# A change to a kernel

A Trainium2 kernel in Tile. Each change is traced through the code before it is run; then its result is given, and at the end why.

## The inputs

From the reference program:

~~~python
kernel_name = 'mk_macaron_d1_jaxref_r8_122c66'
~~~

The reference program's inputs, by name, type and shape:

~~~text
L0_attn_x: float32 [4, 512, 512]
L0_attn_Wq: float32 [512, 4096]
L0_attn_Wk: float32 [512, 1024]
L0_attn_Wv: float32 [512, 1024]
L0_attn_Wo: float32 [4096, 512]
L0_attn_bo: float32 [512]
L0_ffn_Wq: float32 [64, 512]
L0_ffn_Wr: float32 [48, 64]
L0_ffn_aux_keys: float32 [128, 64]
L0_ffn_aux_values: float32 [128, 512]
L0_ffn_Wvd: float32 [32, 512]
L0_ffn_Wvu: float32 [512, 32]
L0_ffn_Wu1: float32 [128, 512]
L0_ffn_bu1: float32 [128]
L0_ffn_Wu2: float32 [1, 128]
L0_ffn_bu2: float32 [1]
L0_ffn_gate_w1: float32 []
L0_ffn_gate_bias: float32 []
L0_ffn_log_rel: float32 [128]
~~~

## The kernel

This version passes the check below.

~~~python
import math
from contextlib import ExitStack
import numpy as np
import concourse.bass as bass
import concourse.tile as tile
from concourse import mybir
from concourse.masks import make_identity
from concourse._compat import with_exitstack
F32 = mybir.dt.float32
F32R = mybir.dt.float32r
AF = mybir.ActivationFunctionType
ALU = mybir.AluOpType
AX = mybir.AxisListType
P = 128
B, T, C = 4, 512, 512
H, G, D = 32, 8, 128
REP = H // G
NT = B * T // P
TPB = T // P
NCH = C // P
BOT, RDIM, NSLOT, VB = 64, 48, 128, 32
EPS = 1e-5
NEG = -3.0e38
BIG = 3.0e38
GELU_C = 2.0 * math.sqrt(2.0 / math.pi)
QK = D ** -0.5
@with_exitstack
def block_kernel(ctx: ExitStack, tc: tile.TileContext, a: dict, out: bass.AP):
    nc = tc.nc
    V, S, PL, PE, SY = nc.vector, nc.scalar, nc.gpsimd, nc.tensor, nc.sync
    cp = ctx.enter_context(tc.tile_pool(name="cp", bufs=1))
    sp = ctx.enter_context(tc.tile_pool(name="sp", bufs=2))
    pp = ctx.enter_context(tc.tile_pool(name="pp", bufs=2, space=bass.MemoryType.PSUM))
    dp = ctx.enter_context(tc.tile_pool(name="dp", bufs=1, space=bass.MemoryType.DRAM))
    S.preload_act_table_set("natural_log_exp_and_others")
    def ps(tag, bufs, name):
        return pp.tile([P, 512], F32, tag=tag, bufs=bufs, name=name)
    def ps_proj(name):
        return ps("pj", 2, name)
    def ps_t(name):
        return ps("pt", 2, name)
    def const(name, shape, src=None, dt=F32):
        t = cp.tile(shape, dt, tag=name, name=name)
        if src is not None:
            SY.dma_start(t, src)
        return t
    acc = {}
    def acc_tile(t):
        acc[t] = sp.tile([P, C], F32, tag="acc", bufs=10, name=f"acc{t}")
        return acc[t]
    x_ap = a["x"]
    def xrow(ap, t):
        return ap[t * P : (t + 1) * P, :]
    ident = const("ident", [P, P])
    make_identity(nc, ident)
    mv1 = const("mv1", [P, NT, 2])
    negm1 = const("negm1", [P, NT])
    r1 = const("r1", [P, NT])
    nv1 = const("nv1", [P, NT])
    ln1 = const("ln1", [P, NT])
    gt1 = const("gt1", [P, NT])
    mv3 = const("mv3", [P, NT, 2])
    r3 = const("r3", [P, NT])
    nv3 = const("nv3", [P, NT])
    ln3 = const("ln3", [P, NT])
    gt3 = const("gt3", [P, NT])
    def bn(x_tile, mv):
        st = sp.tile([P, 6], F32, tag="st6", bufs=3, name="st6")
        V.bn_stats(st, x_tile)
        V.bn_aggr(mv, st)
    def rstd(var, mean, r, negm, k):
        ve = sp.tile([P, k], F32, tag="ve", bufs=2, name="ve")
        y = sp.tile([P, k], F32, tag="yy", bufs=2, name="yy")
        w = sp.tile([P, k], F32, tag="yw", bufs=2, name="yw")
        V.tensor_scalar_add(ve, var, EPS)
        S.activation(y, ve, AF.Ln)
        S.activation(y, y, AF.Exp, scale=-0.5)
        V.tensor_mul(w, y, y)
        V.tensor_mul(w, w, ve)
        V.tensor_scalar(w, w, -0.5, 1.5, ALU.mult, ALU.add)
        V.tensor_mul(r, y, w)
        V.tensor_scalar_mul(negm, mean, -1.0)
    for t in range(NT):
        xt = acc_tile(t) if t < 2 * TPB else sp.tile([P, C], F32, tag="xl", bufs=2, name=f"xs{t}")
        SY.dma_start(xt, xrow(x_ap, t))
        bn(xt, mv1[:, t, :])
        if t % 4 == 3:
            s = slice(t - 3, t + 1)
            rstd(mv1[:, s, 1], mv1[:, s, 0], r1[:, s], negm1[:, s], 4)
    fw = const("fw", [P, NCH, 192], a["fw"])
    wr = const("wr", [RDIM, BOT], a["wr"])
    wrt = const("wrt", [BOT, RDIM], a["wrt"])
    kt = const("kt", [BOT, NSLOT], a["kt"])
    lr = const("lr", [P, NSLOT], a["lr"].partition_broadcast(P))
    bu1 = const("bu1", [P, P], a["bu1"].partition_broadcast(P))
    wu2 = const("wu2", [P, P], a["wu2"].partition_broadcast(P))
    nbu2 = const("nbu2", [P, 1], a["bu2"].partition_broadcast(P))
    ngw1 = const("ngw1", [P, 1], a["gw1"].partition_broadcast(P))
    ngb = const("ngb", [P, 1], a["gb"].partition_broadcast(P))
    bo = const("bo", [P, C], a["bo"].partition_broadcast(P))
    cos = const("cos", [P, T], a["cos"])
    sin = const("sin", [P, T], a["sin"])
    mask = const("mask", [P, T], a["mask"])
    for c_ in (nbu2, ngw1, ngb):
        V.tensor_scalar_mul(c_, c_, -1.0)
    ones = const("ones", [P, P])
    V.memset(ones, 1.0 / (B * T))
    gm = const("gm", [BOT, 2 * NSLOT])
    p0 = ps_t("p_rk")
    PE.matmul(p0[:RDIM, :NSLOT], wrt, kt, start=True, stop=True)
    rkt = sp.tile([P, NSLOT], F32, tag="fs0", bufs=2, name="rkt")
    V.tensor_copy(rkt[:RDIM], p0[:RDIM, :NSLOT])
    p1 = ps_t("p_g")
    PE.matmul(p1[:BOT, :NSLOT], wr, rkt[:RDIM], start=True, stop=True)
    V.tensor_scalar_mul(gm[:, :NSLOT], p1[:BOT, :NSLOT], 1.0 / math.sqrt(RDIM))
    V.tensor_scalar_mul(gm[:, NSLOT:], kt, 1.0 / math.sqrt(BOT))
    avt = sp.tile([P, NCH, P], F32, tag="wraw", bufs=2, name="avt")
    wvd = sp.tile([P, NCH, P], F32, tag="wraw", bufs=2, name="wvd")
    SY.dma_start(avt, a["avt"])
    SY.dma_start(wvd, a["wvd"])
    v2 = const("v2", [P, P])
    p2 = ps_t("p_v2")
    for c in range(NCH):
        PE.matmul(p2[:, :P], avt[:, c, :], wvd[:, c, :], start=(c == 0), stop=(c == NCH - 1))
    V.tensor_copy(v2, p2[:, :P])
    wvu = sp.tile([P, C], F32, tag="wraw", bufs=2, name="wvu")
    SY.dma_start(wvu, a["wvu"])
    ws = const("ws", [P, C], None, F32R)
    V.tensor_scalar_mul(wvu, wvu, 0.5)
    V.tensor_copy(ws, wvu)
    for q in (32, 96):
        V.tensor_sub(ws[q : q + 32], wvu[q : q + 32], ws[q : q + 32].bitcast(F32))
    zst = {}
    def ffn_front(t, xt, negm, r, lcol, zpersist):
        h = sp.tile([P, C], F32, tag="h", bufs=2, name=f"h{t}")
        PL.tensor_scalar(h, xt, negm, r, ALU.add, ALU.mult)
        pt = ps_t(f"pht{t}")
        for c in range(NCH):
            PE.transpose(pt[:, c * P : (c + 1) * P], h[:, c * P : (c + 1) * P], ident)
        ht = sp.tile([P, NCH, P], F32, tag="ht", bufs=1, name=f"ht{t}")
        S.copy(ht.rearrange("p c t -> p (c t)"), pt)
        V.scalar_tensor_tensor(xt, h, 0.5, xt, ALU.mult, ALU.add)
        pj = ps_proj(f"pfp{t}")
        for c in range(NCH):
            PE.matmul(pj[:, :192], ht[:, c, :], fw[:, c, :], start=(c == 0), stop=(c == NCH - 1))
        q = sp.tile([P, BOT], F32, tag="fq", bufs=1, name=f"fq{t}")
        S.copy(q, pj[:, :BOT])
        xg = sp.tile([P, P], F32, tag="xg", bufs=2, name=f"xg{t}")
        V.tensor_add(xg, pj[:, BOT:192], bu1)
        pq = ps_t(f"pq{t}")
        PE.transpose(pq[:BOT, :P], q, ident)
        qt = sp.tile([BOT, P], F32, tag="fqt", bufs=1, name=f"fqt{t}")
        S.copy(qt, pq[:BOT, :P])
        pr = ps_t(f"pr{t}")
        PE.matmul(pr[:, : 2 * NSLOT], qt, gm, start=True, stop=True)
        ra = sp.tile([P, 2, NSLOT], F32, tag="ra", bufs=2, name=f"ra{t}")
        V.tensor_add(
            ra,
            pr[:, : 2 * NSLOT].rearrange("p (a n) -> p a n", a=2),
            lr.unsqueeze(1).broadcast_to([P, 2, NSLOT]),
        )
        m8 = sp.tile([P, 8], F32, tag="m8", bufs=2, name=f"m8{t}")
        rp = sp.tile([P, NSLOT], F32, tag="fs0", bufs=2, name=f"rp{t}")
        V.max(m8, ra[:, 0, :])
        V.match_replace(rp, m8, ra[:, 0, :], NEG)
        V.tensor_tensor(rp, rp, ra[:, 0, :], ALU.is_equal)
        V.scalar_tensor_tensor(rp, rp, NEG, ra[:, 1, :], ALU.mult, ALU.add)
        mx = sp.tile([P, 1], F32, tag="mx", bufs=3, name=f"mx{t}")
        V.tensor_reduce(mx, rp, AX.X, ALU.max, negate=True)
        l = sp.tile([P, 1], F32, tag="fl", bufs=3, name=f"fl{t}")
        S.activation(rp, rp, AF.Exp, bias=mx, accum_out=l)
        V.reciprocal(l, l)
        V.tensor_scalar_mul(rp, rp, l)
        pw = ps_t(f"pw{t}")
        PE.transpose(pw[:, :P], rp, ident)
        wt = sp.tile([P, P], F32, tag="wt", bufs=1, name=f"wt{t}")
        S.copy(wt, pw[:, :P])
        pz = ps_t(f"pz{t}")
        PE.matmul(pz[:, :P], v2, wt, start=True, stop=True)
        if zpersist and t >= 2 * TPB:
            z = cp.tile([P, P], F32R, tag=f"z{t}", name=f"z{t}")
        else:
            z = sp.tile([P, P], F32R, tag="zt", bufs=4, name=f"zt{t}")
        S.copy(z, pz[:, :P])
        V.tensor_sub(z[64:128], pz[64:128, :P], z[64:128].bitcast(F32))
        zst[t] = z
        if zpersist and t < 2 * TPB:
            SY.dma_start(xrow(z_d, t), z.bitcast(F32))
        g1 = sp.tile([P, P], F32, tag="g1", bufs=2, name=f"g1{t}")
        S.activation(g1, xg, AF.Square)
        PL.tensor_scalar(g1, g1, 0.044715, 1.0, ALU.mult, ALU.add)
        PL.tensor_mul(g1, g1, xg)
        PL.tensor_scalar(g1, g1, BIG, -54.0, ALU.min, ALU.max)
        S.activation(g1, g1, AF.Exp, scale=-GELU_C)
        PL.tensor_mul(xg, xg, wu2)
        V.tensor_scalar_add(g1, g1, 1.0)
        V.reciprocal(g1, g1)
        g2 = sp.tile([P, P], F32, tag="g2", bufs=1, name=f"g2{t}")
        V.tensor_tensor_reduce(
            out=g2, in0=g1, in1=xg, scale=1.0, scalar=0.0, op0=ALU.mult, op1=ALU.add, accum_out=lcol
        )
    def logvar(var, r, nv):
        vh = sp.tile([P, NT], F32, tag="lv0", bufs=1, name="vh")
        w = sp.tile([P, NT], F32, tag="lv1", bufs=1, name="lvw")
        d = sp.tile([P, NT], F32, tag="lv2", bufs=1, name="lvd")
        e = sp.tile([P, NT], F32, tag="lv3", bufs=1, name="lve")
        V.tensor_mul(vh, r, r)
        V.tensor_mul(vh, vh, var)
        V.tensor_scalar_add(w, vh, 1.0)
        V.tensor_scalar_add(d, w, -1.0)
        S.activation(w, w, AF.Ln)
        V.tensor_scalar(e, d, 0.0, None, ALU.is_equal)
        V.tensor_scalar_max(d, d, 1e-30)
        V.reciprocal(d, d)
        V.tensor_mul(d, d, w)
        V.tensor_add(d, d, e)
        V.tensor_mul(d, d, vh)
        s = sp.tile([P, 1], F32, tag="lvs", bufs=1, name="lvs")
        V.tensor_reduce(s, d, AX.X, ALU.add)
        pm = ps_t("pmean")
        PE.matmul(pm[:, :1], ones, s, start=True, stop=True)
        V.tensor_scalar_add(s, pm[:, :1], 1e-6)
        V.reciprocal(s, s)
        V.tensor_scalar(nv, d, s, 0.5, ALU.mult, ALU.mult)
    def gate(lcols, nv, g, k):
        e = sp.tile([P, k], F32, tag="ge", bufs=2, name="ge")
        V.tensor_scalar(e, lcols, nbu2, -80.0, ALU.subtract, ALU.max)
        S.activation(e, e, AF.Exp, scale=-1.0)
        V.tensor_scalar_add(e, e, 1.0)
        V.reciprocal(e, e)
        V.scalar_tensor_tensor(e, e, 2.5, nv, ALU.mult, ALU.add)
        V.tensor_scalar(e, e, 0.0, 5.0, ALU.max, ALU.min)
        V.tensor_scalar(e, e, -0.5, 1.0 / 1.5, ALU.add, ALU.mult)
        V.tensor_scalar(e, e, 0.0, 1.0, ALU.max, ALU.min)
        V.tensor_scalar(e, e, ngw1, ngb, ALU.mult, ALU.add)
        V.tensor_scalar_min(e, e, 80.0)
        S.activation(e, e, AF.Exp)
        V.tensor_scalar_add(e, e, 1.0)
        V.reciprocal(e, e)
        V.scalar_tensor_tensor(g, e, 0.05, e, ALU.is_ge, ALU.mult)
    def ffn_back(t, xt, gcol):
        po = ps_t(f"pfo{t}")
        PE.matmul(po, zst[t], ws, start=True, stop=True)
        V.scalar_tensor_tensor(xt, po, gcol, xt, ALU.mult, ALU.add)
    xh, xl = {}, {}
    def ln2(t):
        xt = acc[t]
        mv = sp.tile([P, 2], F32, tag="mv2", bufs=2, name=f"mv2{t}")
        bn(xt, mv)
        rr = sp.tile([P, 2], F32, tag="rr2", bufs=2, name=f"rr2{t}")
        rstd(mv[:, 1:2], mv[:, 0:1], rr[:, 0:1], rr[:, 1:2], 1)
        h = sp.tile([P, C], F32, tag="h", bufs=2, name=f"xn{t}")
        PL.tensor_scalar(h, xt, rr[:, 1:2], rr[:, 0:1], ALU.add, ALU.mult)
        PL.tensor_add(xt, xt, bo)
        k = t // 2
        if t % 2 == 0:
            xh[k] = sp.tile([P, NCH, 256], F32R, tag="xh", bufs=4, name=f"xh{k}")
            xl[k] = sp.tile([P, NCH, 256], F32R, tag="xl_", bufs=4, name=f"xl{k}")
        pt = ps_t(f"pxt{t}")
        for c in range(NCH):
            PE.transpose(pt[:, c * P : (c + 1) * P], h[:, c * P : (c + 1) * P], ident)
        pv = pt.rearrange("p (c t) -> p c t", c=NCH)
        o = (t % 2) * P
        S.copy(xh[k][:, :, o : o + P], pv)
        V.tensor_sub(xl[k][:, :, o : o + P], pv, xh[k][:, :, o : o + P].bitcast(F32))
    def split_w(src, tag, bufs, name):
        raw = sp.tile([P, 512], F32, tag="wraw", bufs=2, name=f"raw_{name}")
        SY.dma_start(raw, src)
        w = sp.tile([P, 2, 512], F32R, tag=tag, bufs=bufs, name=name)
        S.copy(w[:, 0, :], raw)
        PL.tensor_sub(w[:, 1, :], raw, w[:, 0, :].bitcast(F32))
        return w
    W = {}
    def load_w(key):
        hf, kind, g, r = key
        nm = f"w{kind}{hf}_{g}_{r}"
        if kind == "k":
            W[key] = split_w(a["wk"][g], "wkv", 2, nm)
        elif kind == "v":
            W[key] = split_w(a["wv"][g], "wkv", 2, nm)
        elif kind == "q":
            W[key] = split_w(a["wq"][g * REP + r], "wq", 4, nm)
        else:
            W[key] = split_w(a["wo"][g * REP + r], "wo", 5, nm)
    def proj(dst, w, k):
        for c in range(NCH):
            wh = w[:, 0, c * P : (c + 1) * P]
            wl = w[:, 1, c * P : (c + 1) * P]
            PE.matmul(dst, wh, xh[k][:, c, :], start=(c == 0), stop=False)
            PE.matmul(dst, wh, xl[k][:, c, :], start=False, stop=False)
            PE.matmul(dst, wl, xh[k][:, c, :], start=False, stop=(c == NCH - 1))
    def rope(pq, ct, st, shape, hi, lo, name):
        t1 = sp.tile([P, 512], F32, tag="rt1", bufs=1, name=f"t1{name}")
        rr = sp.tile([P, 512], F32, tag="rt2", bufs=3, name=f"rr{name}")
        def v(x, o=0, n=P):
            x = x[o : o + n]
            return x.rearrange("p (u t) -> p u t", u=shape) if shape > 1 else x
        def tb(x, o=0, n=P):
            x = x[o : o + n]
            return x.unsqueeze(1).broadcast_to([n, shape, 512 // shape]) if shape > 1 else x
        V.tensor_mul(v(t1), v(pq), tb(ct))
        V.tensor_mul(v(rr, 0, 64), v(pq, 64, 64), tb(st, 64, 64))
        V.tensor_mul(v(rr, 64, 64), v(pq, 0, 64), tb(st, 0, 64))
        PL.tensor_add(rr, rr, t1)
        S.copy(hi, rr)
        PL.tensor_sub(lo, rr, hi.bitcast(F32))
        return rr
    KV = {}
    QQ = {}
    def kv_proj(hf, g, b):
        nm = f"{hf}_{g}_{b}"
        pk = ps_proj(f"pk{nm}")
        for p in range(2):
            proj(pk[:, p * 256 : (p + 1) * 256], W[(hf, "k", g, 0)], b * 2 + p)
        kk = sp.tile([P, 2, 512], F32R, tag="kk", bufs=2, name=f"kk{nm}")
        kr = rope(pk, cos, sin, 1, kk[:, 0, :], kk[:, 1, :], f"k{nm}")
        pv = ps_proj(f"pv{nm}")
        for p in range(2):
            proj(pv[:, p * 256 : (p + 1) * 256], W[(hf, "v", g, 0)], b * 2 + p)
        vt = sp.tile([P, 512], F32, tag="vt", bufs=1, name=f"vt{nm}")
        S.copy(vt, pv)
        pt = ps_t(f"pvt{nm}")
        for j in range(TPB):
            PE.transpose(pt[:, j * P : (j + 1) * P], vt[:, j * P : (j + 1) * P], ident)
        vv = sp.tile([P, 2, 512], F32R, tag="vv", bufs=2, name=f"vv{nm}")
        S.copy(vv[:, 0, :], pt)
        V.tensor_sub(vv[:, 1, :], pt, vv[:, 0, :].bitcast(F32))
        KV[(g, b)] = (kk, vv, kr)
    def q_proj(hf, g, b, p):
        nm = f"{hf}_{g}_{b}_{p}"
        qs = []
        for u in range(2):
            pq = ps_proj(f"pq{nm}_{u}")
            for w in range(2):
                proj(pq[:, w * 256 : (w + 1) * 256], W[(hf, "q", g, 2 * u + w)], b * 2 + p)
            qq = sp.tile([P, 2, 512], F32R, tag="qq", bufs=3, name=f"qq{nm}_{u}")
            rr = rope(
                pq,
                cos[:, p * 256 : (p + 1) * 256],
                sin[:, p * 256 : (p + 1) * 256],
                2,
                qq[:, 0, :],
                qq[:, 1, :],
                f"q{nm}_{u}",
            )
            qs.append((qq, rr))
        QQ[(g, b, p)] = qs
    PP = {}
    def part_a(hf, g, b, i):
        kk, vv, kr = KV[(g, b)]
        n = (i + 1) * P
        pr = []
        for r in range(REP):
            qq, rr = QQ[(g, b, i // 2)][r // 2]
            o = (r % 2) * 256 + (i % 2) * P
            s = ps("psc", 2, f"s{hf}{g}{b}{i}{r}")
            if i == 0:
                PE.matmul(s[:, :n], rr[:, o : o + P], kr[:, :n], start=True, stop=True)
            else:
                PE.matmul(s[:, :n], qq[:, 0, o : o + P], kk[:, 0, :n], start=True, stop=False)
                PE.matmul(s[:, :n], qq[:, 0, o : o + P], kk[:, 1, :n], start=False, stop=False)
                PE.matmul(s[:, :n], qq[:, 1, o : o + P], kk[:, 0, :n], start=False, stop=True)
            pb = sp.tile([P, 512], F32, tag="pb", bufs=5, name=f"pb{hf}{g}{b}{i}{r}")
            mx = sp.tile([P, 2], F32, tag="amx", bufs=6, name=f"mx{hf}{g}{b}{i}{r}")
            V.tensor_tensor_reduce(
                out=pb[:, :n],
                in0=s[:, :n],
                in1=mask[:, T - n :],
                scale=-QK,
                scalar=BIG,
                op0=ALU.add,
                op1=ALU.min,
                accum_out=mx[:, 0:1],
            )
            S.activation(
                pb[:, :n], pb[:, :n], AF.Exp, scale=-1.0, bias=mx[:, 0:1], accum_out=mx[:, 1:2]
            )
            V.reciprocal(mx[:, 1:2], mx[:, 1:2])
            PL.tensor_scalar(pb[:, :n], pb[:, :n], mx[:, 1:2], 1.0, ALU.mult, ALU.mult)
            pr.append(pb)
        PP[(g, b, i)] = pr
    def part_b(hf, g, b, i):
        kk, vv, kr = KV[(g, b)]
        pr = PP.pop((g, b, i))
        nm = f"{hf}{g}{b}{i}"
        po = ps("po", 1, f"po{nm}")
        for j in range(i + 1):
            pt = ps_t(f"ppt{nm}{j}")
            for r in range(REP):
                PE.transpose(pt[:, r * P : (r + 1) * P], pr[r][:, j * P : (j + 1) * P], ident)
            tt = sp.tile([P, 2, 512], F32R, tag="tt", bufs=3, name=f"tt{nm}{j}")
            S.copy(tt[:, 0, :], pt)
            V.tensor_sub(tt[:, 1, :], pt, tt[:, 0, :].bitcast(F32))
            vh = vv[:, 0, j * P : (j + 1) * P]
            vl = vv[:, 1, j * P : (j + 1) * P]
            PE.matmul(po, vh, tt[:, 0, :], start=(j == 0), stop=False)
            PE.matmul(po, vl, tt[:, 0, :], start=False, stop=False)
            PE.matmul(po, vh, tt[:, 1, :], start=False, stop=(j == i))
        ot = sp.tile([P, 2, 512], F32R, tag="ot", bufs=1, name=f"ot{nm}")
        S.copy(ot[:, 0, :], po)
        V.tensor_sub(ot[:, 1, :], po, ot[:, 0, :].bitcast(F32))
        return ot
    def part_c(hf, g, b, i, ot):
        py = ps("py", 1, f"py{hf}{g}{b}{i}")
        for r in range(REP):
            w = W[(hf, "o", g, r)]
            oh = ot[:, 0, r * P : (r + 1) * P]
            ol = ot[:, 1, r * P : (r + 1) * P]
            PE.matmul(py, oh, w[:, 0, :], start=(r == 0), stop=False)
            PE.matmul(py, oh, w[:, 1, :], start=False, stop=False)
            PE.matmul(py, ol, w[:, 0, :], start=False, stop=(r == REP - 1))
        xt = acc[b * TPB + i]
        V.tensor_add(xt, py, xt)
    x1_d = dp.tile([B * T, C], F32, tag="x1d", name="x1d")
    z_d = dp.tile([2 * TPB * P, P], F32, tag="zd", name="z_d")
    base_d = dp.tile([B * T, C], F32, tag="based", name="based")
    logvar(mv1[:, :, 1], r1, nv1)
    def ffn1_acc(b):
        for t in range(b * TPB, (b + 1) * TPB):
            ffn_front(t, acc[t], negm1[:, t : t + 1], r1[:, t : t + 1], ln1[:, t : t + 1], False)
        s = slice(b * TPB, (b + 1) * TPB)
        gate(ln1[:, s], nv1[:, s], gt1[:, s], TPB)
        for t in range(b * TPB, (b + 1) * TPB):
            ffn_back(t, acc[t], gt1[:, t : t + 1])
    def ffn1_spill(k):
        ts_ = []
        for t in (2 * k, 2 * k + 1):
            xt = sp.tile([P, C], F32, tag="xl", bufs=2, name=f"xf{t}")
            SY.dma_start(xt, xrow(x_ap, t))
            ffn_front(t, xt, negm1[:, t : t + 1], r1[:, t : t + 1], ln1[:, t : t + 1], False)
            ts_.append((t, xt))
        s = slice(2 * k, 2 * k + 2)
        gate(ln1[:, s], nv1[:, s], gt1[:, s], 2)
        for t, xt in ts_:
            ffn_back(t, xt, gt1[:, t : t + 1])
            SY.dma_start(xrow(x1_d, t), xt)
    def load_x1(t):
        xt = acc_tile(t)
        SY.dma_start(xt, xrow(x1_d, t))
        ln2(t)
    def ffn3(t, spill):
        xt = acc[t]
        bn(xt, mv3[:, t, :])
        nm = sp.tile([P, 1], F32, tag="nm3", bufs=2, name=f"nm3{t}")
        rstd(mv3[:, t, 1:2], mv3[:, t, 0:1], r3[:, t : t + 1], nm, 1)
        ffn_front(t, xt, nm, r3[:, t : t + 1], ln3[:, t : t + 1], True)
        if spill:
            SY.dma_start(xrow(base_d, t), xt)
    units = []
    for hf in range(2):
        for g in range(G):
            for b in (2 * hf, 2 * hf + 1):
                for i in range(TPB):
                    units.append((hf, g, b, i))
    def wkeys(hf, g):
        ks = [(hf, "k", g, 0), (hf, "v", g, 0)]
        ks += [(hf, "q", g, r) for r in range(REP)]
        ks += [(hf, "o", g, r) for r in range(REP)]
        return ks
    groups = [(hf, g) for hf in range(2) for g in range(G)]
    wq_list = []
    for hg in groups:
        wq_list += wkeys(*hg)
    wpos = [0]
    def load_until(n):
        while wpos[0] < min(n, len(wq_list)):
            load_w(wq_list[wpos[0]])
            wpos[0] += 1
    ffn1_acc(0)
    for t in range(TPB):
        ln2(t)
    load_until(10)
    def pre(n):
        hf, g, b, i = units[n]
        if i == 0:
            kv_proj(hf, g, b)
        if i % 2 == 0:
            q_proj(hf, g, b, i // 2)
    def extra(n):
        hf, g, b, i = units[n]
        if hf == 0:
            if g == 0 and b == 0 and i == 1:
                ffn1_acc(1)
                for t in range(TPB, 2 * TPB):
                    ln2(t)
            if 1 <= g <= 4 and b == 0 and i == 1:
                ffn1_spill(2 * TPB // 2 + g - 1)
            if g == 7 and b == 1:
                ffn3(i, True)
                for t in ((8, 9), (10,), (11,), ())[i]:
                    load_x1(t)
        else:
            if g == 0 and b == 2:
                ffn3(TPB + i, True)
                for t in ((12, 13), (14,), (15,), ())[i]:
                    load_x1(t)
            if g == 7 and b == 3:
                ffn3(2 * TPB + i, False)
    pre(0)
    part_a(*units[0])
    for n in range(len(units)):
        if n + 1 < len(units):
            pre(n + 1)
            part_a(*units[n + 1])
        gi, within = divmod(n, 8)
        load_until(10 * gi + 10 + (10 * within) // 7)
        ot = part_b(*units[n])
        extra(n)
        part_c(*units[n], ot)
    for t in range(3 * TPB, NT):
        ffn3(t, False)
    logvar(mv3[:, :, 1], r3, nv3)
    gate(ln3, nv3, gt3, NT)
    for t in range(2 * TPB):
        acc_tile(t)
    for t in list(range(2 * TPB, NT)) + list(range(2 * TPB)):
        xt = acc[t]
        if t < 2 * TPB:
            SY.dma_start(xt, xrow(base_d, t))
            z = sp.tile([P, P], F32R, tag="zt", bufs=4, name=f"zr{t}")
            zr = sp.tile([P, P], F32, tag="wt", bufs=1, name=f"zf{t}")
            SY.dma_start(zr, xrow(z_d, t))
            V.tensor_copy(z, zr)
            zst[t] = z
        ffn_back(t, xt, gt3[:, t : t + 1])
        SY.dma_start(xrow(out, t), xt)
def _tables():
    f = (np.float32(1.0) / np.power(
        np.float64(10000.0), (np.arange(0, D, 2, dtype=np.float32) / np.float32(D)).astype(np.float64)
    ).astype(np.float32)).astype(np.float32)
    ang = (np.arange(T, dtype=np.float32)[None, :] * f[:, None]).astype(np.float32).astype(np.float64)
    c, s = np.cos(ang).astype(np.float32), np.sin(ang).astype(np.float32)
    mask = np.zeros((P, T), np.float32)
    mask[:, T - P :] = np.where(np.arange(P)[None, :] <= np.arange(P)[:, None], 0.0, NEG)
    return np.concatenate([c, c]), np.concatenate([s, -s]), mask
def kernel(**inputs):
    import concourse.bacc as bacc
    from concourse.bass_utils import run_bass_kernel_spmd
    i = {k: np.asarray(v) for k, v in inputs.items()}
    perm = np.concatenate([np.arange(0, D, 2), np.arange(1, D, 2)])
    def heads(w, n, order):
        return w.reshape(NCH, P, n, D)[..., order].transpose(2, 1, 0, 3).reshape(n, P, NCH * D)
    def chunks(wt):
        return wt.reshape(NCH, P, wt.shape[1]).transpose(1, 0, 2)
    cos, sin, mask = _tables()
    fw = np.concatenate([chunks(i["L0_ffn_Wq"].T), chunks(i["L0_ffn_Wu1"].T)], axis=2)
    arrays = {
        "x": i["L0_attn_x"].reshape(B * T, C),
        "wq": heads(i["L0_attn_Wq"], H, perm),
        "wk": heads(i["L0_attn_Wk"], G, perm),
        "wv": heads(i["L0_attn_Wv"], G, np.arange(D)),
        "wo": i["L0_attn_Wo"].reshape(H, P, C),
        "bo": i["L0_attn_bo"].reshape(C),
        "fw": fw,
        "wr": i["L0_ffn_Wr"],
        "wrt": i["L0_ffn_Wr"].T,
        "kt": i["L0_ffn_aux_keys"].T,
        "avt": chunks(i["L0_ffn_aux_values"].T),
        "wvd": np.tile(chunks(i["L0_ffn_Wvd"].T), (1, 1, 4)),
        "wvu": np.tile(i["L0_ffn_Wvu"].T, (4, 1)),
        "bu1": i["L0_ffn_bu1"].reshape(P),
        "wu2": i["L0_ffn_Wu2"].reshape(P),
        "bu2": i["L0_ffn_bu2"].reshape(1),
        "gw1": i["L0_ffn_gate_w1"].reshape(1),
        "gb": i["L0_ffn_gate_bias"].reshape(1),
        "lr": i["L0_ffn_log_rel"].reshape(NSLOT),
        "cos": cos,
        "sin": sin,
        "mask": mask,
    }
    nc = bacc.Bacc("TRN2", target_bir_lowering=False, num_devices=1)
    feed, aps = {}, {}
    for name, arr in arrays.items():
        arr = np.ascontiguousarray(arr)
        feed[f"in_{name}_dram"] = arr
        aps[name] = nc.dram_tensor(
            f"in_{name}_dram", arr.shape, mybir.dt.from_np(arr.dtype), kind="ExternalInput"
        ).ap()
    out = nc.dram_tensor("out_0_dram", (B * T, C), F32, kind="ExternalOutput").ap()
    with tile.TileContext(nc) as tc:
        block_kernel(tc, aps, out)
    r = run_bass_kernel_spmd(nc, [feed], core_ids=[0])
    return r.results[0]["out_0_dram"].reshape(B, T, C)
~~~

## The check

Each version is built for the chip and then run in the instruction-level simulator with its race detector on. The run must end, and the outputs must be finite and agree with the reference within bounds. A version can fail by a data race, a semaphore race, a deadlock, NaN or inf, wrong values, a read of memory that it has not written, or a refusal by the build. The simulator fills memory that was never written with NaN and refuses most reads of bytes that still belong to an earlier tile. Tile gives a tile its slot at its first write; tiles of one tag take their slots in the order in which the code first writes them, while other ready work may be reordered; a deadlock over slots is found when the kernel is built.

## Change 1, to the kernel above

~~~diff
--- before.py
+++ after.py
@@ -46,7 +46,7 @@
         return t
     acc = {}
     def acc_tile(t):
-        acc[t] = sp.tile([P, C], F32, tag="acc", bufs=10, name=f"acc{t}")
+        acc[t] = sp.tile([P, C], F32, tag="acc", bufs=9, name=f"acc{t}")
         return acc[t]
     x_ap = a["x"]
     def xrow(ap, t):
@@ -81,7 +81,7 @@
         V.tensor_mul(r, y, w)
         V.tensor_scalar_mul(negm, mean, -1.0)
     for t in range(NT):
-        xt = acc_tile(t) if t < 2 * TPB else sp.tile([P, C], F32, tag="xl", bufs=2, name=f"xs{t}")
+        xt = acc_tile(t) if t < 2 * TPB else sp.tile([P, C], F32, tag="h", bufs=3, name=f"xs{t}")
         SY.dma_start(xt, xrow(x_ap, t))
         bn(xt, mv1[:, t, :])
         if t % 4 == 3:
@@ -132,7 +132,7 @@
         V.tensor_sub(ws[q : q + 32], wvu[q : q + 32], ws[q : q + 32].bitcast(F32))
     zst = {}
     def ffn_front(t, xt, negm, r, lcol, zpersist):
-        h = sp.tile([P, C], F32, tag="h", bufs=2, name=f"h{t}")
+        h = sp.tile([P, C], F32, tag="h", bufs=3, name=f"h{t}")
         PL.tensor_scalar(h, xt, negm, r, ALU.add, ALU.mult)
         pt = ps_t(f"pht{t}")
         for c in range(NCH):
@@ -177,14 +177,14 @@
         S.copy(wt, pw[:, :P])
         pz = ps_t(f"pz{t}")
         PE.matmul(pz[:, :P], v2, wt, start=True, stop=True)
-        if zpersist and t >= 2 * TPB:
+        if zpersist and t >= 3 * TPB:
             z = cp.tile([P, P], F32R, tag=f"z{t}", name=f"z{t}")
         else:
             z = sp.tile([P, P], F32R, tag="zt", bufs=4, name=f"zt{t}")
         S.copy(z, pz[:, :P])
         V.tensor_sub(z[64:128], pz[64:128, :P], z[64:128].bitcast(F32))
         zst[t] = z
-        if zpersist and t < 2 * TPB:
+        if zpersist and t < 3 * TPB:
             SY.dma_start(xrow(z_d, t), z.bitcast(F32))
         g1 = sp.tile([P, P], F32, tag="g1", bufs=2, name=f"g1{t}")
         S.activation(g1, xg, AF.Square)
@@ -249,7 +249,7 @@
         bn(xt, mv)
         rr = sp.tile([P, 2], F32, tag="rr2", bufs=2, name=f"rr2{t}")
         rstd(mv[:, 1:2], mv[:, 0:1], rr[:, 0:1], rr[:, 1:2], 1)
-        h = sp.tile([P, C], F32, tag="h", bufs=2, name=f"xn{t}")
+        h = sp.tile([P, C], F32, tag="h", bufs=3, name=f"xn{t}")
         PL.tensor_scalar(h, xt, rr[:, 1:2], rr[:, 0:1], ALU.add, ALU.mult)
         PL.tensor_add(xt, xt, bo)
         k = t // 2
@@ -281,7 +281,7 @@
         elif kind == "q":
             W[key] = split_w(a["wq"][g * REP + r], "wq", 4, nm)
         else:
-            W[key] = split_w(a["wo"][g * REP + r], "wo", 5, nm)
+            W[key] = split_w(a["wo"][g * REP + r], "wo", 4, nm)
     def proj(dst, w, k):
         for c in range(NCH):
             wh = w[:, 0, c * P : (c + 1) * P]
@@ -290,8 +290,8 @@
             PE.matmul(dst, wh, xl[k][:, c, :], start=False, stop=False)
             PE.matmul(dst, wl, xh[k][:, c, :], start=False, stop=(c == NCH - 1))
     def rope(pq, ct, st, shape, hi, lo, name):
-        t1 = sp.tile([P, 512], F32, tag="rt1", bufs=1, name=f"t1{name}")
-        rr = sp.tile([P, 512], F32, tag="rt2", bufs=3, name=f"rr{name}")
+        t1 = sp.tile([P, 512], F32, tag="rt", bufs=5, name=f"t1{name}")
+        rr = sp.tile([P, 512], F32, tag="rt", bufs=5, name=f"rr{name}")
         def v(x, o=0, n=P):
             x = x[o : o + n]
             return x.rearrange("p (u t) -> p u t", u=shape) if shape > 1 else x
@@ -317,7 +317,7 @@
         pv = ps_proj(f"pv{nm}")
         for p in range(2):
             proj(pv[:, p * 256 : (p + 1) * 256], W[(hf, "v", g, 0)], b * 2 + p)
-        vt = sp.tile([P, 512], F32, tag="vt", bufs=1, name=f"vt{nm}")
+        vt = sp.tile([P, 512], F32, tag="rt", bufs=5, name=f"vt{nm}")
         S.copy(vt, pv)
         pt = ps_t(f"pvt{nm}")
         for j in range(TPB):
@@ -333,7 +333,7 @@
             pq = ps_proj(f"pq{nm}_{u}")
             for w in range(2):
                 proj(pq[:, w * 256 : (w + 1) * 256], W[(hf, "q", g, 2 * u + w)], b * 2 + p)
-            qq = sp.tile([P, 2, 512], F32R, tag="qq", bufs=3, name=f"qq{nm}_{u}")
+            qq = sp.tile([P, 2, 512], F32R, tag="qq", bufs=4, name=f"qq{nm}_{u}")
             rr = rope(
                 pq,
                 cos[:, p * 256 : (p + 1) * 256],
@@ -360,7 +360,7 @@
                 PE.matmul(s[:, :n], qq[:, 0, o : o + P], kk[:, 0, :n], start=True, stop=False)
                 PE.matmul(s[:, :n], qq[:, 0, o : o + P], kk[:, 1, :n], start=False, stop=False)
                 PE.matmul(s[:, :n], qq[:, 1, o : o + P], kk[:, 0, :n], start=False, stop=True)
-            pb = sp.tile([P, 512], F32, tag="pb", bufs=5, name=f"pb{hf}{g}{b}{i}{r}")
+            pb = sp.tile([P, 512], F32, tag="pb", bufs=8, name=f"pb{hf}{g}{b}{i}{r}")
             mx = sp.tile([P, 2], F32, tag="amx", bufs=6, name=f"mx{hf}{g}{b}{i}{r}")
             V.tensor_tensor_reduce(
                 out=pb[:, :n],
@@ -412,7 +412,7 @@
         xt = acc[b * TPB + i]
         V.tensor_add(xt, py, xt)
     x1_d = dp.tile([B * T, C], F32, tag="x1d", name="x1d")
-    z_d = dp.tile([2 * TPB * P, P], F32, tag="zd", name="z_d")
+    z_d = dp.tile([3 * TPB * P, P], F32, tag="zd", name="z_d")
     base_d = dp.tile([B * T, C], F32, tag="based", name="based")
     logvar(mv1[:, :, 1], r1, nv1)
     def ffn1_acc(b):
@@ -425,7 +425,7 @@
     def ffn1_spill(k):
         ts_ = []
         for t in (2 * k, 2 * k + 1):
-            xt = sp.tile([P, C], F32, tag="xl", bufs=2, name=f"xf{t}")
+            xt = sp.tile([P, C], F32, tag="h", bufs=3, name=f"xf{t}")
             SY.dma_start(xt, xrow(x_ap, t))
             ffn_front(t, xt, negm1[:, t : t + 1], r1[:, t : t + 1], ln1[:, t : t + 1], False)
             ts_.append((t, xt))
@@ -485,38 +485,40 @@
                     ln2(t)
             if 1 <= g <= 4 and b == 0 and i == 1:
                 ffn1_spill(2 * TPB // 2 + g - 1)
-            if g == 7 and b == 1:
-                ffn3(i, True)
-                for t in ((8, 9), (10,), (11,), ())[i]:
-                    load_x1(t)
-        else:
-            if g == 0 and b == 2:
-                ffn3(TPB + i, True)
-                for t in ((12, 13), (14,), (15,), ())[i]:
-                    load_x1(t)
-            if g == 7 and b == 3:
-                ffn3(2 * TPB + i, False)
+        if n >= 7 * 8:
+            m = n - 57 if hf == 0 or g == 0 else n - 121
+            if 0 <= m < 8:
+                t = m + (0 if n < 80 else 2 * TPB)
+                ffn3(t, t < 2 * TPB)
+                if n < 80:
+                    for u in ((), (), (8,), (9, 10), (11,), (), (12,), (13, 14))[m]:
+                        load_x1(u)
+            elif n == 65:
+                load_x1(15)
     pre(0)
     part_a(*units[0])
     for n in range(len(units)):
+        if n == 0:
+            pre(1)
+        if n + 2 < len(units):
+            pre(n + 2)
         if n + 1 < len(units):
-            pre(n + 1)
             part_a(*units[n + 1])
         gi, within = divmod(n, 8)
         load_until(10 * gi + 10 + (10 * within) // 7)
         ot = part_b(*units[n])
         extra(n)
         part_c(*units[n], ot)
-    for t in range(3 * TPB, NT):
-        ffn3(t, False)
+    ffn3(NT - 1, False)
     logvar(mv3[:, :, 1], r3, nv3)
     gate(ln3, nv3, gt3, NT)
-    for t in range(2 * TPB):
-        acc_tile(t)
     for t in list(range(2 * TPB, NT)) + list(range(2 * TPB)):
+        if t < 2 * TPB:
+            acc_tile(t)
         xt = acc[t]
         if t < 2 * TPB:
             SY.dma_start(xt, xrow(base_d, t))
+        if t < 3 * TPB:
             z = sp.tile([P, P], F32R, tag="zt", bufs=4, name=f"zr{t}")
             zr = sp.tile([P, P], F32, tag="wt", bufs=1, name=f"zf{t}")
             SY.dma_start(zr, xrow(z_d, t))
@@ -577,7 +579,7 @@
             f"in_{name}_dram", arr.shape, mybir.dt.from_np(arr.dtype), kind="ExternalInput"
         ).ap()
     out = nc.dram_tensor("out_0_dram", (B * T, C), F32, kind="ExternalOutput").ap()
-    with tile.TileContext(nc) as tc:
+    with tile.TileContext(nc, schedule_with_timeline_sim=True) as tc:
         block_kernel(tc, aps, out)
     r = run_bass_kernel_spmd(nc, [feed], core_ids=[0])
     return r.results[0]["out_0_dram"].reshape(B, T, C)
~~~

### Trace

1. Hunks, in order.
- `acc` goes from 10 to 9 slots.
- `xs`, `xf`, `h` and `xn` share tag `h`, now 3 slots; tag `xl` disappears.
- z tiles 8–11 use `zt` and go to `z_d`; only z12–z15 stay in `cp`. `z_d` has 12·128 rows.
- `wo` goes from 5 to 4 slots.
- `t1`, `rr` and `vt` share tag `rt`, 5 slots (formerly 1+3+1).
- `qq` goes from 3 to 4, `pb` from 5 to 8.
- `extra` runs one `ffn3` per unit, over n=57..64 and n=121..127, with the `load_x1` calls respread.
- The main loop runs `pre` two units ahead.
- The tail has one `ffn3`, takes `acc` tiles lazily and reloads z for t<12.
- `TileContext` gets `schedule_with_timeline_sim=True`.

2. Space, bytes per partition. acc −2048, xl −4096, h +2048, persistent z −2048 (four of 512), wo −4096 (one of 4096), rt 0, qq +4096, pb +3·2048=+6144. The sum is −12288+12288=0. SBUF use is exactly that of the passing version. PSUM tags are untouched: pj 2, pt 2, psc 2, po 1, py 1, eight banks. No space refusal.

3. Tag `h`. In `ffn1_spill` the first writes run xf8, h8, xf9, h9. xf8 and xf9 live until their stores after `gate`. Could h9 starve? h8's readers are the four transposes and `V.scalar_tensor_tensor(xt, h, 0.5, xt, ...)`, all in `ffn_front(8)` and none dependent on h9. Slots come from a free pool, so h9 takes h8's slot while xf8 and xf9 hold the other two. A strict rotation would have put h9 on xf8's slot, but allocation is from the free slots. In the first phase each `xs` dies after `bn`. `ln2` holds one `h` at a time. Closed.

4. Does `ffn3` run on a finished tile? Unit n is 64·hf + 8·g + 4·(b mod 2) + i. Tile 0 gets its last `part_c` at n=56; `ffn3(0)` is in `extra(57)`. Tile 7 ends at n=63; `ffn3(7)` is at n=64, where g==0 and m=7. In the second half tile 8 ends at n=120, and n=121 gives m=0, t=8. n=127 gives m=6, t=14. Tile 15 ends at n=127 and `ffn3(NT - 1, False)` follows the loop. Units 72..119 give negative m. n=65 gives m=8, so the `elif` loads 15. All sixteen tiles are treated once, in order.

5. `acc` with 9 slots. Tiles 0–7 hold eight. acc8 at n=59 takes the ninth. acc9 and acc10 at n=60 need acc0 and acc1, last used by the `base_d` stores at n=57 and n=58. acc11 at n=61 uses acc2 (n=59). acc12 at n=63 uses acc3 (n=60). acc13 and acc14 at n=64 use acc4 and acc5 (n=61, 62). acc15 at n=65 uses acc6 (n=63). Each wait points to earlier code. In the tail acc8–15 are live and one slot is free; tile 0 takes it, tile 1 takes one released after an output store of t=8 onward. Taking all eight before the loop would have been the danger, and the new `acc_tile(t)` inside the loop avoids it.

6. Does the deeper `pre` read `xh` too early? `pre(4)` at n=2 reads xh2 and xh3; `extra(1)` made them with `ln2(4..7)`. `pre(64)` at n=62 calls `kv_proj(1,0,2)`, reading xh4 and xh5, that is tiles 8–11, loaded at n=59, 60, 60, 61. `pre(68)` at n=66 reads xh6 and xh7; tiles 12 (n=63), 13, 14 (n=64), 15 (n=65) are in. Slots of `xh`: xh4 at n=59 replaces xh0, last read by `pre(56)` at n=54; xh5 at n=60 replaces xh1, last read by `pre(58)` at n=56; xh6 at n=63 replaces xh2 (`pre(60)`, n=58); xh7 at n=64 replaces xh3 (`pre(62)`, n=60). All writers and releasers stand earlier.

7. Attention tiles with two units of look-ahead. At even n, `pre(n + 2)` makes two `qq` while the pair for n and n+1 awaits `part_a(n+1)`: four live, four slots. The pair before that was last read by `part_a(n-1)` at iteration n−2. `kk` and `vv`: when n+2 opens a block, the block two back ended with `part_b(n-3)`; two live, two slots. `pb`: `part_a(n+1)` and `part_b(n)` need 8 at once, and there are 8.

8. `rt` with 5 slots. A block's opening writes t1k, rrk, vt, t1q0, rrq0, t1q1, rrq1. rrk, rrq0 and rrq1 wait for `part_a` with i==0, one iteration later. Each t1 dies at `PL.tensor_add(rr, rr, t1)`, vt at its transposes. The peak need is rrk, rrq0, t1q1, rrq1, four. The i==2 rr tiles die at `PL.tensor_sub`. No starvation.

9. Are weights present for `pre(8gi+8)`, now emitted at within=6? `load_until` at within=5 gives 10·gi+10+7, so k, v, q0–q3 and o0 of the next group are emitted. Their slots: new k (within=1) waits for old k, read by `pre(8gi+4)` at within=2; new q0 (within=3) waits for `pre(8gi+6)` at within=4. Those releasers are later in the code than the loads, but they use only old weights, so no cycle.

10. `wo` with 4 slots: the sharpest deadlock question. New o0, emitted at within=5, must wait for old o0, released by `part_c(8gi+7)`. It holds one `wraw` slot and o1's raw holds the other, so o2's raw also waits. Does `part_c(8gi+7)`, or anything before it, need `wraw`? k, v and q of the next group precede o0 in `wraw` order and have been copied; `pre(8gi+8)` and `pre(8gi+9)` need only those. `part_c` reads old weights. Blocked copies do not hold back other ready work in the scheduler. The wait ends.

11. z spill. `xrow(z_d, t)` reaches row 1536 for t=11, matching `[3 * TPB * P, P]`. In the tail t=8..11 take `zr` from `z_d`, copy into F32R `z`, and rebind `zst[t]`; the four `zt` slots turn over after each `ffn_back`. t=12..15 keep z from `cp`, written in `ffn_front`. `base_d` is read only for t<8, and written for exactly those by `ffn3(t, t < 2 * TPB)`. `x1_d` rows are stored at g=1..4, before n=59.

12. The keyword `schedule_with_timeline_sim=True` has its definition outside the printed lines; it can only be read as a choice of scheduling order. Dependencies and semaphores are Tile's either way. No new operand changes engine or memory.

13. Weighing. No step left a fault. The riskiest new access is `kv_proj(1,0,2)` at n=62 reading xh5, closed by `(8,), (9, 10), (11,)` at m=2..4, that is n=59..61. The tightest slot count is `wo` at 4, closed by `part_c` reading only old weights. The remaining doubt is the unseen keyword and the scheduler's treatment of full tags. The forecast is a pass.

Verdict before the run: it passes the check (chance of passing: 86 in 100).

### Result

The version passed the check.

## Why change 1 passed

A near version read memory that it had not written, or went out of bounds:

~~~text
RuntimeError: Attempt to read data for sbuf tensor xh5_10737 (id: 1620) accessed memory that's potentially conflicting with
  - xh1_628 (line 257, id: 169)
~~~

From that version to this one:

~~~diff
--- before.py
+++ after.py
@@ -486,15 +486,14 @@
             if 1 <= g <= 4 and b == 0 and i == 1:
                 ffn1_spill(2 * TPB // 2 + g - 1)
-            if g == 7 and b == 1:
-                ffn3(i, True)
-                for t in ((8,), (9, 10), (11,), ())[i]:
-                    load_x1(t)
-        else:
-            if g == 0 and b == 2:
-                ffn3(TPB + i, True)
-                for t in ((12, 13), (14,), (15,), ())[i]:
-                    load_x1(t)
-            if g == 7 and b == 3:
-                ffn3(2 * TPB + i, False)
+        if n >= 7 * 8:
+            m = n - 57 if hf == 0 or g == 0 else n - 121
+            if 0 <= m < 8:
+                t = m + (0 if n < 80 else 2 * TPB)
+                ffn3(t, t < 2 * TPB)
+                if n < 80:
+                    for u in ((), (), (8,), (9, 10), (11,), (), (12,), (13, 14))[m]:
+                        load_x1(u)
+            elif n == 65:
+                load_x1(15)
     pre(0)
     part_a(*units[0])
@@ -511,6 +510,5 @@
         extra(n)
         part_c(*units[n], ot)
-    for t in range(3 * TPB, NT):
-        ffn3(t, False)
+    ffn3(NT - 1, False)
     logvar(mv3[:, :, 1], r3, nv3)
     gate(ln3, nv3, gt3, NT)
@@ -582,5 +580,5 @@
         ).ap()
     out = nc.dram_tensor("out_0_dram", (B * T, C), F32, kind="ExternalOutput").ap()
-    with tile.TileContext(nc) as tc:
+    with tile.TileContext(nc, schedule_with_timeline_sim=True) as tc:
         block_kernel(tc, aps, out)
     r = run_bass_kernel_spmd(nc, [feed], core_ids=[0])
~~~

The change emits projections two units ahead, so every `ln2` that fills an `xh` pair must stand before the `pre` that reads it. One of the tightest places is `pre(64)`, emitted at n=62 ahead of `extra(62)`. It calls `kv_proj(1,0,2)`, which reads `xh[4]` and `xh[5]`, tiles 8 to 11. In this version `((), (), (8,), (9, 10), (11,), ...)[m]` with m = n−57 loads tile 11 at n=61, so both halves of `xh5` are written first.

The near version used `((8,), (9, 10), (11,), ())[i]` under `g == 7 and b == 1`: tile 8 at n=60, 9 and 10 at n=61, 11 at n=62. Tile 11 thus came after `pre(64)` in the code. The half of `xh5` that tile 11 fills still held the bytes of `xh1`, the earlier tile of that slot among the four. The message names `xh5` and `xh1`; that the reader is a matmul of `proj` is likely.

The near version had the same fault for tile 15: loaded at n=66, after `pre(68)`. Here `elif n == 65` places it in time. The deciding rule, from the code and the message: a read traced before its write is not held for that write, and the simulator refuses most reads of the earlier tile's bytes.

On a chip. No chip run of this version is shown, and a pass in the simulator leaves that open.

The trace in hindsight. Step 6 decided it, and step 13 names the same access. Its numbers recount: tiles 8, 9, 10, 11 at n=59, 60, 60, 61, against `pre(64)` at n=62.

Step 5 is false in "Taking all eight before the loop would have been the danger". An `acc_tile(t)` call takes no slot; the slot comes with the first write, the `base_d` load inside the loop, and the first kernel makes those eight calls before the loop and passes.

Step 7 is also false in "need 8 at once" for `pb`. The first kernel likewise emits `part_a(n+1)` ahead of `part_b(n)`, has five `pb` slots and passes; eight slots give more overlap and are not a need.

The `schedule_with_timeline_sim=True` reading in step 12 rested on an unprinted definition, and step 10 on the scheduler passing over blocked copies. The pass shows that this build is accepted with the keyword and with four `wo` slots; it does not show what the keyword does.

To carry over. When a loop's producers are emitted further ahead, list for each look-ahead read the iteration that emits it and the one that writes each part of its tile. Where both fall in one iteration, check which call stands first.
